# Convolution, bidirectional selective scan, causal attention and top-two expert mixing

A Trainium2 kernel in raw Bass, and a series of changes to it. Each change is traced through the code, then its result is given.

One program runs on all engines in hand-written blocks, and named semaphores such as `m_ready` and `y_done` carry every order between engines. The scan works on eight groups of direction, batch half and step: the tensor engine writes decays, products, states and outputs into PSUM banks, the vector engine scans and multiplies, the scalar engine copies and applies functions, and `gpsimd` prepares scan inputs. Each `unit[u]` collects two 128-column blocks from two `outputs` calls before `gated(u)` reads it. Attention, layer normalisation and a routed mixture of eight experts follow, reusing the same eight banks. The tensor engine's waits keep a bank from being written while another engine still reads it.

## The inputs

The reference program's inputs, by name, type and shape:

~~~text
x: float32 [8, 32, 16, 16]
L0_conv_lin1_w: float32 [32, 32]
L0_conv_lin1_b: float32 [32]
L0_conv_dw_w: float32 [32, 1, 3, 3]
L0_conv_dw_b: float32 [32]
L0_conv_fc_in_w: float32 [32, 32]
L0_conv_mam_in_w: float32 [2, 32, 65]
L0_conv_mam_conv_w: float32 [2, 48, 4]
L0_conv_mam_conv_b: float32 [2, 48]
L0_conv_mam_dt_bias: float32 [2, 1]
L0_conv_mam_A_log: float32 [2, 1]
L0_conv_mam_D: float32 [2, 1]
L0_conv_mam_norm_w: float32 [2, 16]
L0_conv_mam_out_w: float32 [2, 16, 32]
L0_conv_fc_out_w: float32 [32, 32]
L0_conv_bn_g: float32 [32]
L0_conv_bn_b: float32 [32]
L0_conv_conv4_w: float32 [32, 32]
L0_conv_conv4_b: float32 [32]
L1_attn_W_Q: float32 [32, 32]
L1_attn_W_K: float32 [32, 32]
L1_attn_W_V: float32 [32, 32]
L1_ffn_router_w: float32 [32, 8]
L1_ffn_router_b: float32 [8]
L1_ffn_expert_w: float32 [8, 32, 32]
L1_ffn_expert_b: float32 [8, 32]
~~~

## The kernel

This version passes the check below. Parts that the changes do not touch are left out, as marked.

~~~python
from contextlib import ExitStack
import concourse.bass as bass
from concourse import mybir
F32 = mybir.dt.float32
BF16 = mybir.dt.bfloat16
ALU = mybir.AluOpType
ACT = mybir.ActivationFunctionType
AX_X = mybir.AxisListType.X
P = 128
B, C, H, W = 8, 32, 16, 16
L = H * W
BQ = P // C
BH = B // BQ
Q = 128
NC = L // Q
NBLK = BH * NC
N = BH * L
DIRS = 2
DI = 16
TAPS1 = 4
FOLDED = 1
PAD = TAPS1 - 1
HP, WP = H + 2, W + 2
E = 8
EPS = 1e-5
MASKED = -1.0e30
PACKS = {
# ... lines 28 to 43 left out
def program(nc, x_in, pa_in, pb_in, pc_in, pd_in, out):
    ctx = ExitStack()
    with ctx:
        def sb(name, shape, dt=F32):
            return ctx.enter_context(nc.sbuf_tensor(name, shape, dt))
        def sem(name):
            return ctx.enter_context(nc.semaphore(name))
# ... lines 51 to 77 left out
        dt = sb("dt", [P, 32])
        dt_dir = sb("dt_dir", [P, DIRS, NBLK * BQ])
        neg_a = sb("neg_a", [P, 32])
        a_tok = sb("a_tok", [P, 32])
        da = sb("da", [P, 32])
        pfx = sb("pfx", [P, DIRS, BH, BQ, C])
        data1 = sb("data1", [P, 8, BQ, Q])
        lmat = sb("lmat", [P, 8, BQ * Q])
        mmat = sb("mmat", [P, 8, BQ, Q])
        s1t = sb("s1t", [P, DIRS, NBLK, BQ, C])
        yd = sb("yd", [P, DIRS, BH, L])
        wbx = sb("wbx", [P, DIRS, BH, BQ, C])
        hst = sb("hst", [P, DIRS, BH, C])
        cpfx = sb("cpfx", [P, DIRS, BH, Q])
        yg = sb("yg", [P, DIRS, BH, L])
        ysq = sb("ysq", [P, DIRS, BH, L])
        yln = sb("yln", [P, DIRS, BH, L])
        yrs = sb("yrs", [P, DIRS, BH, L])
        yn = sb("yn", [P, DIRS, BH, L])
        out_w = sb("out_w", [P, DIRS, P])
# ... lines 98 to 153 left out
        wtt = sb("wtt", [NC * BQ * E, BH, P])
        mix = lmat[:, :, :].rearrange("p g c -> p (g c)").rearrange("p (k e q c) -> p k e q c", k=NBLK, q=BQ, e=E)
        fin = sb("fin", [P, N])
        banks = ctx.enter_context(nc.psum_tensor("banks", [P, 8, 512], F32))
        bank = [banks[:, i, :] for i in range(8)]
        names = (
            "x_in pa_in pb_in pc_in pd_in stored warmed zeroed ones_ready eps_ready lin1_done lin1_copied "
            "diag_ready conv_part taps_done conv_summed silu_done wc_done wc_copied dt_w_ready proj_w_ready "
            "fold_w_ready dt_done proj_done tap3_ready tapped3 raw_ready centred tapped s1_ready s2_ready "
            "dt_step dt_exp_done dt_log_done dt_ready dt_dir_ready neg_a_ready a_ready da_ready "
            "da_masked cum_done pfx_ready pfxb_done cpfx_ready data1_ready dab_done scanned g_done m_ready "
            "s1t_done s1t_copied wbx_ready h_done h_copied yd_ready y_done yg_ready ysq_ready yms_done "
            "yln_ready yrs_ready yn_ready fold_done out_w_ready mq_ready o_done o_copied bn_stats_done "
            "bn_step bn_avg_done bn_var_ready bn_log bn_rs bn_scale_ready bn_shift_ready conv4_w_ready "
            "shift_done bias_ready conv4_done halved gate_ready x1_ready cen_done cen_ready csq_ready "
            "var_done l1_ready l1r_ready h1_ready q_done q_ready v_done v_copied idz_zeroed bf_ready s_done nmax_ready "
            "hi_ready lo_ready st_done prob_ready o_att_done lden_ready rden_ready o_n_ready t2_ready cen2_done cen2_ready "
            "c2sq_ready var2_done l2_ready l2r_ready h2_ready router_done top1_ready is1_ready rank1_ready "
            "best1_ready pick1_ready rest_ready top2_ready diff_ready is2_ready rank2_ready best2_ready "
            "p2_ready psum2_ready w1_ready w2_ready wfirst_ready pick2_ready wsec_ready w_ready wt_done "
            "wt_copied e_done mix_ready summed last_summed mixed fin_ready".split())
        S = {n: sem(n) for n in names}
        block = ctx.enter_context(nc.Block())
        def blk_of(d, bh, step):
            return NC * bh + (step if d == 0 else NC - 1 - step)
        groups = [(d, bh, step) for d in range(DIRS) for bh in range(BH) for step in range(NC)]
        DT, CUM, HC, PB = 0, 32, 64, 192
# ... lines 181 to 198 left out
        S_BANK = [2, 3, 4, 5, 2, 3, 4, 5]
        ST_BANK = [0, 1, 6, 7, 1, 6, 7, 2]
        O_BANK = [0, 3]
# ... lines 202 to 204 left out
        PE_TAPS = [0, 1, 2, 3]
        DVE_TAPS = [4, 5, 6, 7, 8]
        PROJ_ORDER = [0, 2, 1, 3]
        def blocks(ap):
            return ap.rearrange("p (k q) -> p k q", q=Q)
        def half(ap, bh):
            return ap[:, L * bh:L * bh + L]
        def back(ap):
            n = ap.shape[-1]
            return ap[:, n - 1::-1] if len(ap.shape) == 2 else ap[:, :, n - 1::-1]
        def spread(ap, shape):
            names = "p a b"[:2 * len(ap.shape) - 1]
            parts = names.split()
            return ap.rearrange(f"{' '.join(parts[:-1])} ({parts[-1]} o) -> {' '.join(parts)} o", o=1).to_broadcast(shape)
        @block.sync
        def _(sp):
# ... lines 221 to 224 left out
            for k in range(NBLK):
                sp.wait_ge(S["fin_ready"], k + 1)
                sp.dma_start(out[:, k * Q:(k + 1) * Q], fin[:, k * Q:(k + 1) * Q]).then_inc(S["stored"], 16)
            sp.wait_ge(S["stored"], 16 * NBLK)
        @block.gpsimd
        def _(pool):
            pool.memset(o1p[:, :, :, :], 0.0).then_inc(S["zeroed"], 1)
            pool.memset(o4[:, :, :], 0.0).then_inc(S["zeroed"], 1)
            pool.memset(ones[:, :], 1.0).then_inc(S["ones_ready"], 1)
            pool.memset(ones_k[:, :], 1.0).then_inc(S["ones_ready"], 1)
            pool.wait_ge(S["pa_in"], 16)
            pool.wait_ge(S["pb_in"], 16)
            def steps(i):
                d, bh, step = groups[i]
                k = blk_of(d, bh, step)
                one = packs["ident"] if d == 0 else packs["rev"]
                pool.wait_ge(S["dt_dir_ready"], 1)
                pool.tensor_tensor(data1[:, i, :, :],
                                   one.rearrange("p (o t) -> p o t", o=1).to_broadcast([P, BQ, Q]),
                                   spread(dt_dir[:, d, BQ * k:BQ * k + BQ], [P, BQ, Q]), ALU.mult)\
                    .then_inc(S["data1_ready"], 1)
            def keep(d, bh):
                i = groups.index((d, bh, 0))
                pool.wait_ge(S["scanned"], i + 1)
                pool.wait_ge(S["s1t_copied"], BH * d + bh + 1)
                pool.tensor_tensor(wbx[:, d, bh, :, :], s1t[:, d, blk_of(d, bh, 0), :, :],
                                   spread(lmat[:, i, Q - 1::Q], [P, BQ, C]), ALU.mult).then_inc(S["wbx_ready"], 1)
            def add_tap3(s):
                pool.wait_ge(S["centred"], 3)
                pool.wait_ge(S["tap3_ready"], s)
                if s > 1:
                    pool.wait_ge(S["tapped3"], s - 1)
                pool.tensor_tensor(pre[:, 3, :, 0:L - s], tap3[:, s - 1, :, s:L], pre[:, 3, :, 0:L - s], ALU.add)\
                    .then_inc(S["tapped3"], 1)
# ... lines 259 to 269 left out
            keep(1, 1)
            pool.wait_ge(S["pc_in"], 16)
            pool.memset(idz[:, Q:2 * Q], 0.0).then_inc(S["idz_zeroed"], 1)
            pool.wait_ge(S["idz_zeroed"], 1)
            for k in (0, 2):
                pool.tensor_scalar(idz[:, Q * k:Q * k + Q], packs["ident"], 1.0, None, ALU.mult).then_inc(S["bf_ready"], 1)
            pool.tensor_scalar(caus[:, :], packs["causal"], 1.0, None, ALU.mult).then_inc(S["bf_ready"], 1)
            pool.wait_ge(S["x_in"], 16)
            pool.tensor_scalar(b_half[:, :], packs["conv4_b"], 0.5, None, ALU.mult).then_inc(S["halved"], 1)
            pool.tensor_scalar(x_half[:, :], x4[:, :], 0.5, None, ALU.mult).then_inc(S["halved"], 1)
            for k in range(NC):
                pool.wait_ge(S["mix_ready"], BQ)
                pool.tensor_tensor(mix[:, k, 0:E // 2, :, :], mix[:, k, 0:E // 2, :, :], mix[:, k, E // 2:E, :, :], ALU.add)\
                    .then_inc(S["summed"], 1)
        @block.scalar
        def _(act):
# ... lines 286 to 312 left out
            def raw_copy(n):
                act.wait_ge(S["proj_done"], PROJ_ORDER.index(n) + 1)
                act.activation(raw[:, n - 2, :, :], proj[n], ACT.Copy).then_inc(S["raw_ready"], 1)
            def other_taps(n):
                for s in range(1, TAPS1):
                    col = TAPS1 * n + PAD - s
                    act.activation(tap3[:, s - 1, :, :], raw[:, n - 2, :, :], ACT.Copy,
                                   scale=packs["tap_col"][:, col:col + 1]).then_inc(S["tap3_ready"], 1)
# ... lines 321 to 336 left out
            def silu(n):
# ... lines 338 to 341 left out
                else:
                    if n == 3:
                        act.wait_ge(S["tapped3"], PAD)
                    else:
                        act.wait_ge(S["tapped"], PAD * (n // 2 + 1))
                    src = pre[:, n, :, :]
                act.activation((s1, s2)[g][:, d, :, :], src, ACT.Silu, bias=packs["conv_b"][:, n:n + 1])\
                   .then_inc(S["s2_ready" if g else "s1_ready"], 1)
            def turn_copy(d, bh):
                act.wait_ge(S["s1t_done"], d + 1)
                act.activation(s1t[:, d, NC * bh:NC * bh + NC, :, :].rearrange("p k q c -> p (k q c)"), t_part(d, bh),
                               ACT.Copy).then_inc(S["s1t_copied"], 1)
            def state_copy(d, bh):
                act.wait_ge(S["h_done"], BH * d + bh + 1)
                act.activation(hst[:, d, bh, :], h_ps[:, d, bh, :], ACT.Copy).then_inc(S["h_copied"], 1)
            silu(0)
            silu(1)
# ... lines 359 to 370 left out
            def square(u):
                d, bh = u // BH, u % BH
                act.wait_ge(S["yg_ready"], u + 1)
                act.activation(ysq[:, d, bh, :], yg[:, d, bh, :], ACT.Square).then_inc(S["ysq_ready"], 1)
            def rms(u):
                d, bh = u // BH, u % BH
                act.wait_ge(S["yms_done"], u + 1)
                act.activation(yln[:, d, bh, :], yms[u], ACT.Ln, bias=eps[:, :]).then_inc(S["yln_ready"], 1)
                act.wait_ge(S["yln_ready"], u + 1)
                act.activation(yrs[:, d, bh, :], yln[:, d, bh, :], ACT.Exp, scale=-0.5).then_inc(S["yrs_ready"], 1)
            act.wait_ge(S["eps_ready"], 1)
# ... lines 382 to 413 left out
            def value_copy(bh):
                act.wait_ge(S["v_done"], bh + 1)
                act.activation(val[:, NC * bh:NC * bh + NC, :, :].rearrange("p k q c -> p (k q c)"),
                               bank[6 + bh][:, 0:L], ACT.Copy).then_inc(S["v_copied"], 1)
            def probabilities(b):
                act.wait_ge(S["st_done"], b + 1)
                act.activation(probt[:, b, :], bank[ST_BANK[b]][:, 0:384], ACT.Exp).then_inc(S["prob_ready"], 1)
            def inverse_sums(bh):
                act.wait_ge(S["o_att_done"], bh + 1)
                act.activation(lden[:, bh, :], half(bank[O_BANK[bh]], 1), ACT.Ln).then_inc(S["lden_ready"], 1)
                act.wait_ge(S["lden_ready"], bh + 1)
                act.activation(rden[:, bh, :], lden[:, bh, :], ACT.Exp, scale=-1.0).then_inc(S["rden_ready"], 1)
            def ln2_square(bh):
                act.wait_ge(S["cen2_done"], bh + 1)
                act.activation(c2sq[:, bh, :], cen2_bank[:, 0:L], ACT.Square).then_inc(S["c2sq_ready"], 1)
            def ln2_root(bh):
                act.wait_ge(S["var2_done"], bh + 1)
                act.activation(l2[:, bh, :], router_bank[bh][:, 0:L], ACT.Ln, bias=eps[:, :]).then_inc(S["l2_ready"], 1)
                act.wait_ge(S["l2_ready"], bh + 1)
                act.activation(l2r[:, bh, :], l2[:, bh, :], ACT.Exp, scale=-0.5).then_inc(S["l2r_ready"], 1)
            def second_exp(bh):
                act.wait_ge(S["diff_ready"], bh + 1)
                act.activation(p2[:, bh, :], diff[:, bh, :], ACT.Exp).then_inc(S["p2_ready"], 1)
            def w_copy(bh):
                act.wait_ge(S["wt_done"], bh + 1)
                act.activation(wtt[:, bh, :], wt_bank[bh][0:NC * BQ * E, 0:Q], ACT.Copy)\
                   .then_inc(S["wt_copied"], 1)
            def store_copy(k):
                act.wait_ge(S["mixed"], k + 1)
                act.activation(fin[:, k * Q:(k + 1) * Q], mixed_bank[k % 2][:, 0:Q], ACT.Copy)\
                   .then_inc(S["fin_ready"], 1)
# ... lines 445 to 465 left out
        def _(pe):
            def keep_warm(n, scratch=7):
                for _ in range(n):
                    pe.matmul(bank[scratch][:, :], warm[:, 0:P], warm[:, :], start=True, stop=True)
# ... lines 470 to 477 left out
            pe.matmul(bank[2][:, 0:130], packs["fc_in_t"][0:C, :], packs["mam_in"][0:C, :],
                      start=True, stop=True).then_inc(S["wc_done"], 1)
            pe.wait_ge(S["diag_ready"], len(PE_TAPS))
            for bh in range(BH):
# ... lines 482 to 491 left out
            pe.matmul(bank[6][:, 2 * P:3 * P], packs["wq_t"][0:C, :], packs["wk_t"][0:C, :],
                      start=True, stop=True).then_inc(S["fold_done"], 1)
            keep_warm(5, 7)
            pe.wait_ge(S["dt_w_ready"], 1)
# ... lines 496 to 502 left out
            def project(n):
                pe.wait_ge(S["proj_w_ready"], 1)
                pe.wait_ge(S["wc_copied"], 1)
                if n == 2:
                    pe.wait_ge(S["out_w_ready"], DIRS)
                    pe.wait_ge(S["mq_ready"], 1)
                pe.matmul(proj[n], proj_w[:, n, :, :], o4[:, :, PAD:PAD + L], start=True, stop=True).then_inc(S["proj_done"], 1)
            def project_folded():
                pe.wait_ge(S["fold_w_ready"], 1)
                for k in range(TAPS1):
                    at = k if FOLDED < 2 else 2 * PAD - k
                    mm = pe.matmul(proj[FOLDED], fold_w[:, k, :, :], o4[:, :, at:at + L],
                                   start=(k == 0), stop=(k == TAPS1 - 1))
                mm.then_inc(S["proj_done"], 1)
            def decay_sums():
                pe.wait_ge(S["a_ready"], 1)
                for d in range(DIRS):
                    pe.matmul(cum_ps[:, d, :], packs["tri"][:, P * d:P * d + P],
                              a_tok[:, :].rearrange("p (k d q) -> p d k q", d=DIRS, q=BQ)[:, d, :, :],
                              start=True, stop=True).then_inc(S["cum_done"], 1)
            def transposed(d):
                pe.wait_ge(S["s1_ready"], d + 1)
                pe.wait_ge(S["raw_ready"], d + 1)
                for bh in range(BH):
                    for c in range(NC):
                        mm = pe.transpose(t_part(d, bh)[:, Q * c:Q * c + Q], s1[:, d, bh, Q * c:Q * c + Q], packs["ident"])
                mm.then_inc(S["s1t_done"], 1)
            def decays(i):
                d, bh, step = groups[i]
                k = blk_of(d, bh, step)
                if i == 0:
                    pe.wait_ge(S["da_masked"], 1)
                    pe.wait_ge(S["conv_summed"], 2)
                else:
                    pe.wait_ge(S["scanned"], i)
                for q in range(BQ):
                    col = 8 * k + 4 * d + q
                    mm = pe.transpose(dab_bank[:, Q * q:Q * q + Q],
                                      da[:, col:col + 1].to_broadcast([P, P]),
                                      packs["ident"] if d == 0 else packs["rev"])
                mm.then_inc(S["dab_done"], 1)
            def products(i):
                d, bh, step = groups[i]
                k = blk_of(d, bh, step)
                pe.wait_ge(S["s1_ready"], d + 1)
                pe.wait_ge(S["s2_ready"], d + 1)
                if i:
                    pe.wait_ge(S["m_ready"], i)
                at = slice(Q * (k % NC), Q * (k % NC) + Q)
                for q in range(BQ):
                    r = slice(C * q, C * q + DI)
                    c = s2[r, d, bh, at]
                    mm = pe.matmul(g_ps[:, q, :], s1[r, d, bh, at], c if d == 0 else back(c), start=True, stop=True)
                mm.then_inc(S["g_done"], 1)
            def prefix_rows(d):
                pe.wait_ge(S["pfx_ready"], DIRS * BH)
                if d == 1:
                    pe.wait_ge(S["cpfx_ready"], 1)
                    pe.wait_ge(S["h_copied"], BH)
                for bh in range(BH):
                    mm = pe.transpose(pb_ps[:, bh, :], pfx[:, d, bh, :, :].rearrange("p q c -> p (q c)"),
                                      packs["ident"])
                mm.then_inc(S["pfxb_done"], 1)
            def states(d, bh):
                pe.wait_ge(S["s1t_copied"], BH * d + bh + 1)
                pe.wait_ge(S["wbx_ready"], BH * d + bh + 1)
                pe.wait_ge(S["cpfx_ready"], d + 1)
                if d + bh:
                    pe.wait_ge(S["h_copied"], BH * d + bh)
                k = blk_of(d, bh, 0)
                for q in range(BQ):
                    mm = pe.matmul(h_ps[C * q:C * q + C, d, bh, :], s1t[:, d, k, q, :], wbx[:, d, bh, q, :],
                                   start=True, stop=True)
                mm.then_inc(S["h_done"], 1)
            def outputs(i):
                d, bh, step = groups[i]
                k = blk_of(d, bh, step)
                pe.wait_ge(S["m_ready"], i + 1)
                pe.wait_ge(S["s1t_copied"], BH if i < 2 else BH * DIRS)
                if i >= 4:
                    pe.wait_ge(S["yln_ready"], i // 2 - 1)
                y = [unit[i // 2][C * q:C * q + C, Q * (k % NC):Q * (k % NC) + Q] for q in range(BQ)]
                for q in range(BQ):
                    m = mmat[:, i, q, :]
                    mm = pe.matmul(y[q], s1t[:, d, k, q, :], m if d == 0 else back(m), start=True, stop=(step == 0))
                if step == 1:
                    pe.wait_ge(S["h_copied"], BH * d + bh + 1)
                    pe.wait_ge(S["cpfx_ready"], d + 1)
                    for q in range(BQ):
                        r = slice(C * q, C * q + DI)
                        mm = pe.matmul(y[q], hst[r, d, bh, :], cpfx[r, d, bh, :], start=False, stop=True)
                mm.then_inc(S["y_done"], 1)
            def mean_squares(u):
                d, bh = u // BH, u % BH
                pe.wait_ge(S["ysq_ready"], u + 1)
                pe.matmul(yms[u], packs["mean16"], ysq[:, d, bh, :], start=True, stop=True)\
                  .then_inc(S["yms_done"], 1)
            project(0)
            project(2)
            decay_sums()
            decays(0)
            project_folded()
            transposed(0)
            decays(1)
            prefix_rows(0)
            products(0)
            project(3)
            decays(2)
            products(1)
            outputs(0)
            states(0, 0)
            transposed(1)
            decays(3)
            products(2)
            outputs(1)
            decays(4)
            products(3)
            outputs(2)
            states(0, 1)
            decays(5)
            products(4)
            prefix_rows(1)
            outputs(3)
            mean_squares(0)
            decays(6)
            products(5)
            outputs(4)
            states(1, 0)
            mean_squares(1)
            decays(7)
            products(6)
            outputs(5)
            products(7)
            outputs(6)
            states(1, 1)
            mean_squares(2)
            outputs(7)
            def mixer_out(d, bh):
                pe.wait_ge(S["scanned"], 8)
                pe.wait_ge(S["m_ready"], 8)
                pe.wait_ge(S["out_w_ready"], 2)
                pe.wait_ge(S["yn_ready"], BH * d + bh + 1)
                mm = pe.matmul(o_bank[bh][:, 0:L], out_w[:, d, :], yn[:, d, bh, :], start=(d == 0), stop=(d == 1))
                if d == 1:
                    mm.then_inc(S["o_done"], 1)
            mixer_out(0, 0)
# ... lines 649 to 654 left out
            pe.wait_ge(S["bn_step"], 2)
            pe.matmul(bank[7][:, 0:2], packs["bn_avg"], bn_mv[:, :], start=True, stop=True).then_inc(S["bn_avg_done"], 1)
            keep_warm(5, 6)
            pe.wait_ge(S["bn_shift_ready"], 1)
            pe.matmul(bank[7][:, 2:3], packs["conv4"], bn_v[:, 4:5], start=True, stop=True).then_inc(S["shift_done"], 1)
            pe.wait_ge(S["conv4_w_ready"], 1)
            pe.wait_ge(S["m_ready"], 8)
# ... lines 662 to 675 left out
            def query(bh):
                pe.wait_ge(S["cen_ready"], bh + 1)
                pe.matmul(bank[bh][:, 0:L], mq[:, :], cen[:, bh, :], start=True, stop=True).then_inc(S["q_done"], 1)
            def values(bh):
                pe.wait_ge(S["h1_ready"], bh + 1)
# ... lines 681 to 721 left out
            def less_max(b):
                pe.wait_ge(S["hi_ready"], b // 2 + 1)
                pe.wait_ge(S["lo_ready"], b // 2 + 1)
                st = bank[ST_BANK[b]]
                for part in (nmax_hi, nmax_lo):
                    pe.matmul(st[:, 0:Q], part[:, b, 0:1].to_broadcast([P, P]), idb, start=False, stop=False)
                    mm = pe.matmul(st[:, Q:3 * Q].rearrange("p (k t) -> p k t", t=Q), part[:, b, 1:2].to_broadcast([P, P]), twice,
                                   start=False, stop=part is nmax_lo)
                mm.then_inc(S["st_done"], 1)
            def attend(bh):
                pe.wait_ge(S["v_copied"], bh + 1)
                pe.wait_ge(S["ones_ready"], 2)
                pe.wait_ge(S["prob_ready"], BQ * (bh + 1))
                if bh == 1:
                    pe.wait_ge(S["nmax_ready"], 3 * NC)
                for part in range(2):
                    for k in range(NC):
                        for q in range(BQ):
                            b = BQ * bh + q
                            to = bank[O_BANK[bh]][C * q:C * q + C, L * part + Q * k:L * part + L]
                            by = ones_k[:, :] if part else val[:, NC * bh + k, q, :]
                            mm = pe.matmul(to, by, probt[:, b, 0:L] if k == 0 else probt[:, b, L:3 * Q],
                                           start=(k == 0), stop=(k == 1))
                mm.then_inc(S["o_att_done"], 1)
            def centre2(bh):
                pe.wait_ge(S["t2_ready"], bh + 1)
                if bh == 0:
                    pe.wait_ge(S["nmax_ready"], B)
                else:
                    pe.wait_ge(S["cen2_ready"], 1)
                pe.matmul(cen2_bank[:, 0:L], packs["centre"], t2[:, bh, :], start=True, stop=True).then_inc(S["cen2_done"], 1)
            def variance2(bh):
                pe.wait_ge(S["c2sq_ready"], bh + 1)
                pe.matmul(router_bank[bh][:, 0:L], packs["mean32"], c2sq[:, bh, :], start=True, stop=True)\
                  .then_inc(S["var2_done"], 1)
            def route_bias(bh):
                pe.wait_ge(S["pd_in"], 16)
                pe.wait_ge(S["ones_ready"], 1)
                pe.wait_ge(S["l2r_ready"], bh + 1)
                pe.matmul(router_bank[bh][:, 0:NC * BQ * E], ones[:, :], packs["router_b"][0:1, 0:NC * BQ * E],
                          start=True, stop=False)
            def route(bh):
                pe.wait_ge(S["h2_ready"], bh + 1)
                for c in range(NC):
                    mm = pe.matmul(router_bank[bh][:, BQ * E * c:BQ * E * (c + 1)], h2[:, bh, Q * c:Q * c + Q],
                                   packs["router"], start=False, stop=(c == NC - 1))
                mm.then_inc(S["router_done"], 1)
            def experts(j):
                q, bh = j % BQ, j // BQ
                r = slice(C * q, C * q + C)
                pe.wait_ge(S["h2_ready"], bh + 1)
                if j == 0:
                    pe.wait_ge(S["prob_ready"], B)
                if j >= 4:
                    pe.wait_ge(S["mix_ready"], j - 3)
                for i in range(2):
                    mm = pe.matmul(e_bank[q][:, 256 * i:256 * i + 256], h2[r, bh, Q * i:Q * i + Q],
                                   packs["experts"][r, :], start=True, stop=True)
                mm.then_inc(S["e_done"], 1)
            def weights_turned(bh):
                pe.wait_ge(S["w_ready"], bh + 1)
                pe.wait_ge(S["t2_ready"], BH)
                pe.transpose(wt_bank[bh][0:NC * BQ * E, 0:Q], wtok[:, bh, :, :], packs["ident"])\
                  .then_inc(S["wt_done"], 1)
            def mixed(k):
                bh = k // NC
                o = mixed_bank[k % 2][:, 0:Q]
                pe.wait_ge(S["wt_copied"], bh + 1)
                pe.wait_ge(S["t2_ready"], bh + 1)
                pe.wait_ge(S["cen2_ready"], 2)
                if k >= 2:
                    pe.wait_ge(S["fin_ready"], k - 1)
                r = slice(32 * (k % NC), 32 * (k % NC) + 32)
                pe.matmul(o, packs["experts_b"][r, :], wtt[r, bh, :], start=True, stop=False)
                pe.matmul(o, packs["ident"], t2[:, bh, Q * (k % NC):Q * (k % NC) + Q], start=False, stop=False)
                terms = E // 2
                if bh == 0:
                    pe.wait_ge(S["summed"], k + 1)
                elif k == NBLK - 1:
                    pe.wait_ge(S["last_summed"], 1)
                else:
                    pe.wait_ge(S["mix_ready"], 2 * BQ)
                    terms = E
                for e in range(terms):
                    mm = pe.matmul(o, mix[:, k, e, :, :], packs["ident"], start=False, stop=(e == terms - 1))
                mm.then_inc(S["mixed"], 1)
            query(0)
            query(1)
            for b in range(BQ):
                score_mask(b)
            values(0)
            scores(0)
# ... lines 814 to 824 left out
            score_mask(7)
            scores(1)
            attend(0)
            for b in range(BQ, B):
                turned_mask(b)
            turned_scores(1)
            for b in range(BQ, B):
                less_max(b)
            centre2(0)
            attend(1)
            variance2(0)
            route_bias(0)
            centre2(1)
            route(0)
            keep_warm(2, 2)
            variance2(1)
            experts(0)
            experts(1)
            route_bias(1)
            experts(2)
            route(1)
            experts(3)
            keep_warm(4, 3)
            weights_turned(0)
            experts(4)
            experts(5)
            experts(6)
            experts(7)
            mixed(0)
            mixed(1)
            weights_turned(1)
            mixed(2)
            mixed(3)
        @block.vector
        def _(dve):
            dve.memset(warm[:, :], 0.0).then_inc(S["warmed"], 1)
            dve.memset(eps[:, :], EPS).then_inc(S["eps_ready"], 1)
            dve.wait_ge(S["pa_in"], 16)
            for t in PE_TAPS:
                dve.tensor_scalar(diag[:, t, :], packs["ident"], packs["dw"][:, t:t + 1], None, ALU.mult)\
                   .then_inc(S["diag_ready"], 1)
            steps = 0
            for i, t in enumerate(DVE_TAPS):
                for bh in range(BH):
# ... lines 869 to 874 left out
                    else:
                        dve.wait_ge(S["taps_done"], steps - 1)
                        dve.scalar_tensor_tensor(to, win, packs["dw"][:, t:t + 1],
                                                 conv[:, (i + 1) % 2, bh, :].rearrange("p (h w) -> p h w", h=H),
                                                 ALU.mult, ALU.add).then_inc(S["taps_done"], 1)
                    steps += 1
            for bh in range(BH):
                dve.wait_ge(S["conv_part"], bh + 1)
                dve.wait_ge(S["taps_done"], steps - 1 + bh)
                dve.tensor_tensor(convs[:, bh, :], conv_bank[bh][:, 0:L],
                                  conv[:, (len(DVE_TAPS) + 1) % 2, bh, :], ALU.add).then_inc(S["conv_summed"], 1)
            dve.wait_ge(S["pb_in"], 16)
            dve.wait_ge(S["wc_copied"], 1)
# ... lines 888 to 901 left out
            dve.wait_ge(S["dt_done"], 1)
            dve.tensor_tensor(dt_raw[:, :], dt_ps, packs["dt_bias"], ALU.add).then_inc(S["dt_step"], 1)
            dve.wait_ge(S["dt_step"], 1)
            dve.scalar_tensor_tensor(dt_neg[:, :], dt_raw[:, :], -1.0, dt_raw[:, :], ALU.mult, ALU.min).then_inc(S["dt_step"], 1)
# ... lines 906 to 921 left out
            def tap(n, s):
                if s == 1:
                    dve.wait_ge(S["centred"], n // 2 + 1)
                else:
                    dve.wait_ge(S["tapped"], PAD * (n // 2) + s - 1)
                if n == 2:
                    dve.wait_ge(S["raw_ready"], 1)
# ... lines 929 to 931 left out
                dve.scalar_tensor_tensor(pre[:, n, :, to], src[:, :, of], packs["tap_col"][:, col:col + 1],
                                         pre[:, n, :, to], ALU.mult, ALU.add).then_inc(S["tapped"], 1)
            def scan(i):
                dve.wait_ge(S["dab_done"], i + 1)
                dve.wait_ge(S["data1_ready"], i + 1)
                dve.tensor_tensor_scan(lmat[:, i, :], dab_bank, data1[:, i, :, :].rearrange("p q t -> p (q t)"), 0.0,
                                       ALU.mult, ALU.add).then_inc(S["scanned"], 1)
            def times(i):
                dve.wait_ge(S["g_done"], i + 1)
# ... lines 941 to 944 left out
            def prefix(d):
                dve.wait_ge(S["pfxb_done"], d + 1)
                c1 = 1 if d == 0 else 0
                dve.wait_ge(S["s2_ready"], d + 1)
                dve.tensor_tensor(cpfx[:, d, :, :], pb_ps,
                                  s2[:, d, :, Q * c1:Q * c1 + Q], ALU.mult).then_inc(S["cpfx_ready"], 1)
            def gated(u):
                d, bh = u // BH, u % BH
                dve.wait_ge(S["y_done"], 2 * (u + 1))
                dve.scalar_tensor_tensor(yd[:, d, bh, :], s1[:, d, bh, :], packs["skip_d"][:, d:d + 1],
                                         unit[u], ALU.mult, ALU.add).then_inc(S["yd_ready"], 1)
                dve.wait_ge(S["yd_ready"], u + 1)
                dve.tensor_tensor(yg[:, d, bh, :], yd[:, d, bh, :], s2[:, d, bh, :], ALU.mult)\
                   .then_inc(S["yg_ready"], 1)
            def normed(u):
                d, bh = u // BH, u % BH
                dve.wait_ge(S["yrs_ready"], u + 1)
                dve.tensor_tensor(yn[:, d, bh, :], yg[:, d, bh, :], yrs[:, d, bh, :], ALU.mult)\
                   .then_inc(S["yn_ready"], 1)
            tap(0, 1)
            tap(0, 2)
            tap(0, 3)
# ... lines 967 to 1011 left out
            dve.scalar_tensor_tensor(bn_v[:, 4:5], bn_m[:, 0:1], bn_v[:, 3:4], packs["bn_b"], ALU.mult, ALU.subtract)\
               .then_inc(S["bn_shift_ready"], 1)
            dve.tensor_scalar(conv4_w[:, :], packs["conv4"], bn_v[:, 3:4], None, ALU.mult).then_inc(S["conv4_w_ready"], 1)
            dve.wait_ge(S["shift_done"], 1)
            dve.wait_ge(S["halved"], 1)
# ... lines 1017 to 1044 left out
            def residual(bh):
                dve.wait_ge(S["rden_ready"], bh + 1)
                dve.tensor_tensor(o_n[:, bh, :], half(bank[O_BANK[bh]], 0), rden[:, bh, :], ALU.mult).then_inc(S["o_n_ready"], 1)
                dve.wait_ge(S["o_n_ready"], bh + 1)
                dve.tensor_tensor(t2[:, bh, :], o_n[:, bh, :], x1[:, bh, :], ALU.add).then_inc(S["t2_ready"], 1)
            def ln2_centred(bh):
                dve.wait_ge(S["c2sq_ready"], bh + 1)
                dve.tensor_copy(cen2[:, bh, :], cen2_bank[:, 0:L]).then_inc(S["cen2_ready"], 1)
            def ln2_scale(bh):
                dve.wait_ge(S["l2r_ready"], bh + 1)
                dve.wait_ge(S["cen2_ready"], bh + 1)
                dve.tensor_tensor(h2[:, bh, :], cen2[:, bh, :], l2r[:, bh, :], ALU.mult).then_inc(S["h2_ready"], 1)
# ... lines 1057 to 1059 left out
            def find_top1(bh):
                dve.wait_ge(S["router_done"], bh + 1)
                dve.tensor_reduce(top1[:, bh, :], logits[bh], AX_X, ALU.max).then_inc(S["top1_ready"], 1)
            def find_is1(bh):
                dve.wait_ge(S["top1_ready"], bh + 1)
                dve.tensor_tensor(is1[:, bh, :, :], logits[bh], over(top1, bh), ALU.is_equal)\
                   .then_inc(S["is1_ready"], 1)
            def find_rank1(bh):
                dve.wait_ge(S["is1_ready"], bh + 1)
                dve.tensor_tensor(rank1[:, bh, :, :], is1[:, bh, :, :], rank, ALU.mult).then_inc(S["rank1_ready"], 1)
            def find_best1(bh):
                dve.wait_ge(S["rank1_ready"], bh + 1)
                dve.tensor_reduce(best1[:, bh, :], rank1[:, bh, :, :], AX_X, ALU.max).then_inc(S["best1_ready"], 1)
            def find_pick1(bh):
                dve.wait_ge(S["best1_ready"], bh + 1)
                dve.tensor_tensor(pick1[:, bh, :, :], rank1[:, bh, :, :], over(best1, bh), ALU.is_equal)\
                   .then_inc(S["pick1_ready"], 1)
            def find_rest(bh):
                dve.wait_ge(S["pick1_ready"], bh + 1)
                dve.scalar_tensor_tensor(rest[:, bh, :, :], pick1[:, bh, :, :], MASKED, logits[bh],
                                         ALU.mult, ALU.add).then_inc(S["rest_ready"], 1)
            def find_top2(bh):
                dve.wait_ge(S["rest_ready"], bh + 1)
                dve.tensor_reduce(top2[:, bh, :], rest[:, bh, :, :], AX_X, ALU.max).then_inc(S["top2_ready"], 1)
            def find_is2(bh):
                dve.wait_ge(S["top2_ready"], bh + 1)
                dve.tensor_tensor(diff[:, bh, :], top2[:, bh, :], top1[:, bh, :], ALU.subtract).then_inc(S["diff_ready"], 1)
                dve.tensor_tensor(is2[:, bh, :, :], rest[:, bh, :, :], over(top2, bh), ALU.is_equal)\
                   .then_inc(S["is2_ready"], 1)
            def find_rank2(bh):
                dve.wait_ge(S["is2_ready"], bh + 1)
                dve.tensor_tensor(rank2[:, bh, :, :], is2[:, bh, :, :], rank, ALU.mult).then_inc(S["rank2_ready"], 1)
            def find_best2(bh):
                dve.wait_ge(S["rank2_ready"], bh + 1)
                dve.tensor_reduce(best2[:, bh, :], rank2[:, bh, :, :], AX_X, ALU.max).then_inc(S["best2_ready"], 1)
            def find_psum2(bh):
                dve.wait_ge(S["p2_ready"], bh + 1)
                dve.tensor_scalar(psum2[:, bh, :], p2[:, bh, :], 1.0, None, ALU.add).then_inc(S["psum2_ready"], 1)
            def find_w1(bh):
                dve.wait_ge(S["psum2_ready"], bh + 1)
                dve.reciprocal(w1[:, bh, :], psum2[:, bh, :]).then_inc(S["w1_ready"], 1)
            def find_w2(bh):
                dve.wait_ge(S["w1_ready"], bh + 1)
                dve.tensor_tensor(w2[:, bh, :], w1[:, bh, :], p2[:, bh, :], ALU.mult).then_inc(S["w2_ready"], 1)
                dve.tensor_tensor(wfirst[:, bh, :, :], pick1[:, bh, :, :], over(w1, bh), ALU.mult)\
                   .then_inc(S["wfirst_ready"], 1)
            def find_pick2(bh):
                dve.wait_ge(S["best2_ready"], bh + 1)
                dve.tensor_tensor(pick2[:, bh, :, :], rank2[:, bh, :, :], over(best2, bh), ALU.is_equal)\
                   .then_inc(S["pick2_ready"], 1)
            def find_second(bh):
                dve.wait_ge(S["pick2_ready"], bh + 1)
                dve.wait_ge(S["w2_ready"], bh + 1)
                dve.tensor_tensor(wsec[:, bh, :, :], pick2[:, bh, :, :], over(w2, bh), ALU.mult).then_inc(S["wsec_ready"], 1)
            def find_weights(bh):
                dve.wait_ge(S["wsec_ready"], bh + 1)
                dve.wait_ge(S["wfirst_ready"], bh + 1)
                dve.tensor_tensor(wtok[:, bh, :, :], wsec[:, bh, :, :], wfirst[:, bh, :, :], ALU.add).then_inc(S["w_ready"], 1)
            def weighted(q, blks):
                bh = blks[0] // NC
# ... lines 1120 to 1123 left out
                dve.tensor_tensor(mix[:, blks[0]:blks[0] + n, :, q, :],
                                  e_bank[q][:, :].rearrange("p (k e c) -> p k e c", k=NC, e=E)[:, c0:c0 + n, :, :],
                                  w4[:, c0:c0 + n, q, :].rearrange("p k (e o) -> p k e o", o=1).to_broadcast([P, n, E, C]),
                                  ALU.mult).then_inc(S["mix_ready"], 1)
            for p in range(B // 2):
                row_max(p)
# ... lines 1130 to 1172 left out
            for k in (2, 3):
                for q in range(BQ):
                    weighted(q, [k])
            dve.wait_ge(S["mix_ready"], 3 * BQ)
            dve.tensor_tensor(mix[:, 3, 0:E // 2, :, :], mix[:, 3, 0:E // 2, :, :], mix[:, 3, E // 2:E, :, :], ALU.add)\
               .then_inc(S["last_summed"], 1)
def pack_inputs(inp):
# ... lines 1180 to 1185 left out
    def rep(a):
        return np.tile(a.reshape(C, -1), (BQ, 1))
# ... lines 1188 to 1193 left out
    def top(a):
        o = np.zeros((P, a.shape[1]), f)
        o[:C] = a
        return o
# ... lines 1198 to 1208 left out
    v["fc_in_t"] = top(np.tile(get("fc_in_w").T, (1, BQ)))
# ... lines 1210 to 1222 left out
    v["taps"] = np.tile(taps[FOLDED // 2, FOLDED % 2].reshape(1, -1), (P, 1))
    v["tap_col"] = np.tile(taps.transpose(3, 0, 1, 2).reshape(C, 16), (BQ, 1))
    v["conv_b"] = conv_b.reshape(P, 4)
    v["mask4"] = (img[:, None] == np.arange(BQ)[None]).astype(f)
    per_unit = lambda a: np.tile(np.broadcast_to(a.reshape(1, DIRS, 1), (NBLK, DIRS, BQ)).reshape(1, -1), (P, 1))
# ... lines 1228 to 1240 left out
    v["fc_out"] = top(np.tile(get("fc_out_w"), (1, BQ)))
# ... lines 1242 to 1250 left out
    v["wq_t"] = top(np.tile(g["L1_attn_W_Q"].T, (1, BQ)))
    v["wk_t"] = top(np.tile(g["L1_attn_W_K"].T, (1, BQ)))
# ... lines 1253 to 1256 left out
    v["router_b"] = np.tile(g["L1_ffn_router_b"].reshape(1, E), (P, 16))
    v["experts"] = np.tile(g["L1_ffn_expert_w"].transpose(1, 0, 2).reshape(C, E * C), (BQ, 1))
# ... lines 1259 to 1261 left out
    v["experts_b"] = np.tile(eb.reshape(BQ * E, P), (BQ, 1))
    v["rank"] = np.tile((E - np.arange(E, dtype=f)).reshape(1, E), (P, 16))
# ... lines 1264 to 1270 left out
def kernel(**inputs):
# ... lines 1272 to 1277 left out
    args = [nc.dram_tensor(f"in_{n}", a.shape, _mybir.dt.float32, kind="ExternalInput").ap()
            for n, a in arrays.items()]
    out = nc.dram_tensor("out_0", (P, N), _mybir.dt.float32, kind="ExternalOutput").ap()
# ... lines 1281 to 1285 left out
~~~

## The check

Each version is built for the chip and then run in the instruction-level simulator with its race detector on. The run must end, and the outputs must be finite and agree with the reference within bounds. A version can fail by a data race (a PSUM bank conflict among them), a semaphore race, a deadlock, NaN or inf, wrong values, a read of memory that it has not written, or a refusal by the build. The simulator fills memory that was never written with NaN and refuses most reads of bytes that still belong to an earlier tile.

## Change 1, to the kernel above

~~~diff
--- before.py
+++ after.py
@@ -85,7 +85,7 @@
         lmat = sb("lmat", [P, 8, BQ * Q])
         mmat = sb("mmat", [P, 8, BQ, Q])
         s1t = sb("s1t", [P, DIRS, NBLK, BQ, C])
-        yd = sb("yd", [P, DIRS, BH, L])
+        skip_w = sb("skip_w", [P, DIRS, P])
         wbx = sb("wbx", [P, DIRS, BH, BQ, C])
         hst = sb("hst", [P, DIRS, BH, C])
         cpfx = sb("cpfx", [P, DIRS, BH, Q])
@@ -162,7 +162,7 @@
             "fold_w_ready dt_done proj_done tap3_ready tapped3 raw_ready centred tapped s1_ready s2_ready "
             "dt_step dt_exp_done dt_log_done dt_ready dt_dir_ready neg_a_ready a_ready da_ready "
             "da_masked cum_done pfx_ready pfxb_done cpfx_ready data1_ready dab_done scanned g_done m_ready "
-            "s1t_done s1t_copied wbx_ready h_done h_copied yd_ready y_done yg_ready ysq_ready yms_done "
+            "s1t_done s1t_copied wbx_ready h_done h_copied skip_ready y_done yg_ready ysq_ready yms_done "
             "yln_ready yrs_ready yn_ready fold_done out_w_ready mq_ready o_done o_copied bn_stats_done "
             "bn_step bn_avg_done bn_var_ready bn_log bn_rs bn_scale_ready bn_shift_ready conv4_w_ready "
             "shift_done bias_ready conv4_done halved gate_ready x1_ready cen_done cen_ready csq_ready "
@@ -234,6 +234,9 @@
             pool.memset(ones_k[:, :], 1.0).then_inc(S["ones_ready"], 1)
             pool.wait_ge(S["pa_in"], 16)
             pool.wait_ge(S["pb_in"], 16)
+            for d in range(DIRS):
+                pool.tensor_scalar(skip_w[:, d, :], packs["ident"], packs["skip_d"][:, d:d + 1], None, ALU.mult)\
+                    .then_inc(S["skip_ready"], 1)
             def steps(i):
                 d, bh, step = groups[i]
                 k = blk_of(d, bh, step)
@@ -527,6 +530,17 @@
                     for c in range(NC):
                         mm = pe.transpose(t_part(d, bh)[:, Q * c:Q * c + Q], s1[:, d, bh, Q * c:Q * c + Q], packs["ident"])
                 mm.then_inc(S["s1t_done"], 1)
+            def skipped(i):
+                d, bh, step = groups[i]
+                k, u = blk_of(d, bh, step), i // 2
+                pe.wait_ge(S["skip_ready"], d + 1)
+                pe.wait_ge(S["s1t_copied"], BH if u == 0 else BH * DIRS)
+                if u >= 2:
+                    pe.wait_ge(S["yln_ready"], u - 1)
+                at = slice(Q * (k % NC), Q * (k % NC) + Q)
+                for q in range(BQ):
+                    r = slice(C * q, C * q + C)
+                    pe.matmul(unit[u][r, at], skip_w[r, d, r], s1[r, d, bh, at], start=True, stop=False)
             def decays(i):
                 d, bh, step = groups[i]
                 k = blk_of(d, bh, step)
@@ -578,13 +592,11 @@
                 d, bh, step = groups[i]
                 k = blk_of(d, bh, step)
                 pe.wait_ge(S["m_ready"], i + 1)
-                pe.wait_ge(S["s1t_copied"], BH if i < 2 else BH * DIRS)
-                if i >= 4:
-                    pe.wait_ge(S["yln_ready"], i // 2 - 1)
+                pe.wait_ge(S["s1t_copied"], BH * d + bh + 1)
                 y = [unit[i // 2][C * q:C * q + C, Q * (k % NC):Q * (k % NC) + Q] for q in range(BQ)]
                 for q in range(BQ):
                     m = mmat[:, i, q, :]
-                    mm = pe.matmul(y[q], s1t[:, d, k, q, :], m if d == 0 else back(m), start=True, stop=(step == 0))
+                    mm = pe.matmul(y[q], s1t[:, d, k, q, :], m if d == 0 else back(m), start=False, stop=(step == 0))
                 if step == 1:
                     pe.wait_ge(S["h_copied"], BH * d + bh + 1)
                     pe.wait_ge(S["cpfx_ready"], d + 1)
@@ -608,34 +620,42 @@
             products(0)
             project(3)
             decays(2)
+            skipped(0)
             products(1)
             outputs(0)
             states(0, 0)
             transposed(1)
             decays(3)
             products(2)
+            skipped(1)
             outputs(1)
             decays(4)
             products(3)
+            skipped(2)
             outputs(2)
             states(0, 1)
             decays(5)
             products(4)
             prefix_rows(1)
+            skipped(3)
             outputs(3)
             mean_squares(0)
             decays(6)
             products(5)
+            skipped(4)
             outputs(4)
             states(1, 0)
             mean_squares(1)
             decays(7)
             products(6)
+            skipped(5)
             outputs(5)
             products(7)
+            skipped(6)
             outputs(6)
             states(1, 1)
             mean_squares(2)
+            skipped(7)
             outputs(7)
             def mixer_out(d, bh):
                 pe.wait_ge(S["scanned"], 8)
@@ -951,10 +971,7 @@
             def gated(u):
                 d, bh = u // BH, u % BH
                 dve.wait_ge(S["y_done"], 2 * (u + 1))
-                dve.scalar_tensor_tensor(yd[:, d, bh, :], s1[:, d, bh, :], packs["skip_d"][:, d:d + 1],
-                                         unit[u], ALU.mult, ALU.add).then_inc(S["yd_ready"], 1)
-                dve.wait_ge(S["yd_ready"], u + 1)
-                dve.tensor_tensor(yg[:, d, bh, :], yd[:, d, bh, :], s2[:, d, bh, :], ALU.mult)\
+                dve.tensor_tensor(yg[:, d, bh, :], unit[u], s2[:, d, bh, :], ALU.mult)\
                    .then_inc(S["yg_ready"], 1)
             def normed(u):
                 d, bh = u // BH, u % BH
~~~

The change moves the skip product from `gated` into accumulating matmuls, `skipped(i)`, which open each block of `unit[u]` with a diagonal `skip_w` so that `outputs(i)` adds to it. Two things are to be checked: whether each `start=True` in `skipped` clears no sum still open in its bank, and whether the waits in `skipped` cover everything that `outputs` formerly waited for before writing `unit[u]`.

Each matmul in `skipped` writes rows `slice(C * q, C * q + C)`, one 32-partition quadrant. The Trainium skill's page "PSUM — Partial Sum Buffer" says such a start clears the written bits of the whole bank in that quadrant and keeps the data. `skipped(1)` to `skipped(7)` stand directly before their `outputs`, so the unit's other block is finished or unopened. Between `skipped(0)` and `outputs(0)` comes `products(1)`. Its `g_ps` spans 4 × 128 floats, and `products(2)` already ran while `unit[0]` held a live block, so the banks differ. No open sum is cleared.

`outputs` formerly waited for `m_ready`, `s1t_copied` at 2 or 4, and `yln_ready` at `i // 2 - 1`. `skipped` repeats the last two with equal counts. `m_ready` guards `mmat`, which `outputs` reads and where its wait stays; before `skipped(1)` to `skipped(6)`, `products(i + 1)` has waited for the same count anyway. `skipped(0)` now waits for `s1t_copied` 2 ahead of `products(1)`, and those copies wait for `s1t_done` 1, which `transposed(0)` raised earlier. From unit 2 on, `yln_ready` at `u - 1` also follows `gated(u - 2)` through `yg_ready`, `ysq_ready` and `yms_done`. `skip_ready` covers `skip_w`, and `transposed(d)` had waited for `s1`.

Verdict: it passes the check.

Result: the version passed the check.

## Change 2, on top of change 1

~~~diff
--- before.py
+++ after.py
@@ -642,7 +642,7 @@
             mean_squares(0)
             decays(6)
             products(5)
-            skipped(4)
+            skipped(2)
             outputs(4)
             states(1, 0)
             mean_squares(1)
~~~

The change replaces the call `skipped(4)`, issued just before `outputs(4)`, by a second call of `skipped(2)`. Two things are to be checked: whether the block of `unit[2]` that `outputs(4)` accumulates into has been opened with its own skip term, and whether `unit[1]` keeps its finished sums, with no unordered write, until `gated(1)` has read them.

`outputs(4)` is direction 1, half 0, step 0, and adds into the second block of `unit[2]` with `start=False`. The call before it is now `skipped(2)`, where `i // 2` is 1, so its four `start=True` matmuls go to the first block of `unit[1]`. Nothing opens that block of `unit[2]`, and it ends without its skip term.

`outputs(3)` finished `unit[1]` and raised `y_done` to 4, which lets the vector engine run `gated(1)`, a read of all of `unit[1]`. After `outputs(3)` the tensor engine waits for `ysq_ready` 1, `scanned` 6, `s1_ready` 2, `s2_ready` 2, `m_ready` 5, `skip_ready` 1 and `s1t_copied` 4. `scan(5)` and `times(4)`, which raise `scanned` to 6 and `m_ready` to 5, come before `gated(1)` in the vector engine's program. `gated` raises only `yg_ready`, and its second count reaches the tensor engine through `ysq_ready` 2, first awaited in `mean_squares(1)`, issued later.

The repeated `skipped(2)` therefore writes the bank that `gated(1)` is reading, with no wait on that read between them. This race is met during the run.

Verdict: it fails with a data race.

Result: the version failed with a data race.

~~~text
PsumBankConflict: PSUM bank conflict (core 0): PE WRITE(banks) and the earlier DVE READ(banks) both use PSUM bank 1, partitions 0-31, and nothing orders them: the earlier instruction is DVE instruction #51 and engine PE is only synchronized with DVE instructions through #50. Two engines may not access one 2048-byte PSUM bank within the same 32-partition quadrant at the same time, reads included and whether or not their bytes overlap (here partitions 0-127 on DVE and 0-31 on PE): the bank is one single-ported RAM per partition and the hardware does not arbitrate. On trn2 the NEFF runs to completion and NRT reports TRAINIUM_NC_ERROR_TYPE_PSUM_COLLISION (NRT_EXEC_COMPLETED_WITH_ERR, code 1004), a colliding read can return corrupted data and a colliding Activation or DVE write is mostly dropped; measured for every pairing of a PE write, an Activation read or write and a DVE read or write in one block, clean across quadrants and across banks. Order the two with a semaphore wait, or put them on different banks. (neuron-cc's scheduler fences such pairs, in a pass concourse does not run; Tile serializes the accesses to each PSUM bank.)
[cut]
~~~

## Change 3, on top of change 1

~~~diff
--- before.py
+++ after.py
@@ -620,7 +620,6 @@
             products(0)
             project(3)
             decays(2)
-            skipped(0)
             products(1)
             outputs(0)
             states(0, 0)
~~~

The change removes the call `skipped(0)`, so `outputs(0)` is the first of the scan's output matmuls to write `unit[0]`. Two things are to be checked: whether the block of `unit[0]` written with `start=False` by `outputs(0)` ends as the skip term plus the scan output, and whether the remaining `s1t_copied` wait orders that write after the scalar engine's reads of the bank.

`outputs(0)` writes its block with `start=False`, and `skipped(0)` was the only call that put `skip_w` times `s1` there. `skipped(1)` opens the other block, columns 128 to 255. Where the written bits are clear, the block holds the scan output alone; where they are set, it holds that plus older data. The skip term is absent both ways.

`skipped(0)` reads no `s1t`, yet waited for `s1t_copied` at `BH`, which is 2: that kept the write behind the bank reads of `turn_copy(0, 0)` and `turn_copy(0, 1)`, one increment each. `outputs(0)` waits for `BH * d + bh + 1`, which is 1, so one copy satisfies it. The tensor engine's other waits since `transposed(0)`, among them `scanned` 2 and `m_ready` 1, are not raised by `turn_copy`.

So `outputs(0)` can write while `turn_copy(0, 1)` reads the same bank and quadrants. Disjoint columns do not help, since each bank in a partition is one RAM. The race is met before any value is compared.

Verdict: it fails with a data race.

Result: the version failed with a data race.

~~~text
PsumBankConflict: PSUM bank conflict (core 0): PE WRITE(banks) and the earlier Activation READ(banks) both use PSUM bank 6, partitions 0-31, and nothing orders them: the earlier instruction is Activation instruction #21 and engine PE is only synchronized with Activation instructions through #20. Two engines may not access one 2048-byte PSUM bank within the same 32-partition quadrant at the same time, reads included and whether or not their bytes overlap (here partitions 0-127 on Activation and 0-31 on PE): the bank is one single-ported RAM per partition and the hardware does not arbitrate. On trn2 the NEFF runs to completion and NRT reports TRAINIUM_NC_ERROR_TYPE_PSUM_COLLISION (NRT_EXEC_COMPLETED_WITH_ERR, code 1004), a colliding read can return corrupted data and a colliding Activation or DVE write is mostly dropped; measured for every pairing of a PE write, an Activation read or write and a DVE read or write in one block, clean across quadrants and across banks. Order the two with a semaphore wait, or put them on different banks. (neuron-cc's scheduler fences such pairs, in a pass concourse does not run; Tile serializes the accesses to each PSUM bank.)
[cut]
~~~

## Change 4, to the kernel above

~~~diff
--- before.py
+++ after.py
@@ -780,28 +780,30 @@
                 mm.then_inc(S["e_done"], 1)
             def weights_turned(bh):
                 pe.wait_ge(S["w_ready"], bh + 1)
-                pe.wait_ge(S["t2_ready"], BH)
+                if bh:
+                    pe.wait_ge(S["wt_copied"], 1)
                 pe.transpose(wt_bank[bh][0:NC * BQ * E, 0:Q], wtok[:, bh, :, :], packs["ident"])\
                   .then_inc(S["wt_done"], 1)
-            def mixed(k):
+            def mixed_head(k):
                 bh = k // NC
                 o = mixed_bank[k % 2][:, 0:Q]
-                pe.wait_ge(S["wt_copied"], bh + 1)
                 pe.wait_ge(S["t2_ready"], bh + 1)
                 pe.wait_ge(S["cen2_ready"], 2)
+                if k == 1:
+                    pe.wait_ge(S["rest_ready"], BH)
                 if k >= 2:
                     pe.wait_ge(S["fin_ready"], k - 1)
+                pe.matmul(o, packs["ident"], t2[:, bh, Q * (k % NC):Q * (k % NC) + Q], start=True, stop=False)
+                pe.wait_ge(S["wt_copied"], bh + 1)
                 r = slice(32 * (k % NC), 32 * (k % NC) + 32)
-                pe.matmul(o, packs["experts_b"][r, :], wtt[r, bh, :], start=True, stop=False)
-                pe.matmul(o, packs["ident"], t2[:, bh, Q * (k % NC):Q * (k % NC) + Q], start=False, stop=False)
-                terms = E // 2
-                if bh == 0:
-                    pe.wait_ge(S["summed"], k + 1)
-                elif k == NBLK - 1:
+                pe.matmul(o, packs["experts_b"][r, :], wtt[r, bh, :], start=False, stop=False)
+            def mixed(k):
+                o = mixed_bank[k % 2][:, 0:Q]
+                if k == NBLK - 1:
                     pe.wait_ge(S["last_summed"], 1)
                 else:
-                    pe.wait_ge(S["mix_ready"], 2 * BQ)
-                    terms = E
+                    pe.wait_ge(S["mix_ready"], BQ if k < NC else 2 * BQ)
+                terms = E // 2 if k == NBLK - 1 else E
                 for e in range(terms):
                     mm = pe.matmul(o, mix[:, k, e, :, :], packs["ident"], start=False, stop=(e == terms - 1))
                 mm.then_inc(S["mixed"], 1)
@@ -831,28 +833,37 @@
             for b in range(BQ, B):
                 less_max(b)
             centre2(0)
+            pe.wait_ge(S["o_n_ready"], 1)
+            keep_warm(2, 0)
+            variance2(0)
             attend(1)
-            variance2(0)
             route_bias(0)
-            centre2(1)
             route(0)
-            keep_warm(2, 2)
-            variance2(1)
             experts(0)
             experts(1)
+            keep_warm(2, 0)
+            centre2(1)
+            experts(2)
+            experts(3)
+            variance2(1)
+            pe.wait_ge(S["o_n_ready"], 2)
+            keep_warm(4, 3)
             route_bias(1)
-            experts(2)
             route(1)
-            experts(3)
-            keep_warm(4, 3)
             weights_turned(0)
+            keep_warm(12, 3)
             experts(4)
             experts(5)
             experts(6)
             experts(7)
+            mixed_head(0)
             mixed(0)
+            mixed_head(1)
             mixed(1)
             weights_turned(1)
+            mixed_head(2)
+            mixed_head(3)
+            keep_warm(1, 3)
             mixed(2)
             mixed(3)
         @block.vector
@@ -951,10 +962,7 @@
             def gated(u):
                 d, bh = u // BH, u % BH
                 dve.wait_ge(S["y_done"], 2 * (u + 1))
-                dve.scalar_tensor_tensor(yd[:, d, bh, :], s1[:, d, bh, :], packs["skip_d"][:, d:d + 1],
-                                         unit[u], ALU.mult, ALU.add).then_inc(S["yd_ready"], 1)
-                dve.wait_ge(S["yd_ready"], u + 1)
-                dve.tensor_tensor(yg[:, d, bh, :], yd[:, d, bh, :], s2[:, d, bh, :], ALU.mult)\
+                dve.tensor_tensor(yg[:, d, bh, :], unit[u], s2[:, d, bh, :], ALU.mult)\
                    .then_inc(S["yg_ready"], 1)
             def normed(u):
                 d, bh = u // BH, u % BH
~~~

The change reorders the tensor engine's tail, splits `mixed` into `mixed_head` and `mixed`, alters which `mix` terms are summed there, and makes `gated` multiply `unit[u]` by `s2` directly. Two things are to be checked: whether `unit[u]` already contains the `skip_d` term when `gated` reads it, and whether `mixed` counts each expert once, ordered against the `gpsimd` in-place additions to `mix`.

`outputs` opens each block with the scan product alone, and the removed `scalar_tensor_tensor` was what added `packs["skip_d"]` times `s1`. `gated` now works without that term. `gpsimd` still adds the upper half of `mix[:, k]` into the lower for k = 0 and 1, while `mixed(k)` waits for `mix_ready` 4 and sums eight terms. Experts 4 to 7 can count twice, unordered against the addition.

A third place comes earlier. `weights_turned(0)` reads `wtok` and the identity, yet waited for `t2_ready` 2, which frees the bank `residual(1)` reads, `bank[O_BANK[1]]`. Its target `wt_bank[0]` therefore lies in bank 3. The transpose raises `wt_done` to 1, and the scalar engine's `w_copy(0)` reads that bank. Next on the tensor engine is `keep_warm(12, 3)`: twelve matmuls over all 512 columns of bank 3, without a wait.

`wt_copied` 1 is first awaited in `mixed_head(0)`, so these writes race with the read. `mixed(0)` runs behind that wait, so this collision precedes the `mix` fault and the comparison.

Verdict: it fails with a data race.

Result: the version failed with a data race.

~~~text
PsumBankConflict: PSUM bank conflict (core 0): Activation READ(banks) and the earlier PE WRITE(banks) both use PSUM bank 3, partitions 0-31, and nothing orders them: the earlier instruction is PE instruction #363 and engine Activation is only synchronized with PE instructions through #351. Two engines may not access one 2048-byte PSUM bank within the same 32-partition quadrant at the same time, reads included and whether or not their bytes overlap (here partitions 0-127 on PE and 0-63 on Activation): the bank is one single-ported RAM per partition and the hardware does not arbitrate. On trn2 the NEFF runs to completion and NRT reports TRAINIUM_NC_ERROR_TYPE_PSUM_COLLISION (NRT_EXEC_COMPLETED_WITH_ERR, code 1004), a colliding read can return corrupted data and a colliding Activation or DVE write is mostly dropped; measured for every pairing of a PE write, an Activation read or write and a DVE read or write in one block, clean across quadrants and across banks. Order the two with a semaphore wait, or put them on different banks. (neuron-cc's scheduler fences such pairs, in a pass concourse does not run; Tile serializes the accesses to each PSUM bank.)
[cut]
~~~

## Change 5, on top of change 1

~~~diff
--- before.py
+++ after.py
@@ -537,10 +537,7 @@
                 pe.wait_ge(S["s1t_copied"], BH if u == 0 else BH * DIRS)
                 if u >= 2:
                     pe.wait_ge(S["yln_ready"], u - 1)
-                at = slice(Q * (k % NC), Q * (k % NC) + Q)
-                for q in range(BQ):
-                    r = slice(C * q, C * q + C)
-                    pe.matmul(unit[u][r, at], skip_w[r, d, r], s1[r, d, bh, at], start=True, stop=False)
+                pe.matmul(unit[u], skip_w[:, d, :], s1[:, d, bh, :], start=True, stop=False)
             def decays(i):
                 d, bh, step = groups[i]
                 k = blk_of(d, bh, step)
~~~

The change replaces the four 32-row matmuls per block in `skipped` by one full-width matmul that writes all of `unit[u]` on each call. Two things are to be checked: whether the sums that a unit's first `outputs` call leaves in `unit[u]` survive its second `skipped` call, and whether contracting `skip_w[:, d, :]` over all 128 rows gives the same skip term as the four sub-blocks.

`skipped` runs twice per unit, once for each step, and each call now writes all 256 columns of `unit[u]` with `start=True`. The order for unit 0 is `skipped(0)`, `outputs(0)`, `skipped(1)`, `outputs(1)`; the other units follow the same order. The Trainium skill's page "TensorE: Matmul & The Clock Gate" states that matmuls complete in program order. `outputs(0)` adds its scan product into columns 0 to 127. `skipped(1)` then overwrites these columns with the skip term, and `outputs(1)` adds only into columns 128 to 255. For direction 1 the step-0 block is columns 128 to 255, lost in the same way.

`skip_w[:, d, :]` is `packs["ident"]` scaled per row by `skip_d`, so all 128 rows give the same diagonal term as the four sub-blocks. `gated(u)` waits for `y_done` at `2 * (u + 1)`, behind both steps, so no reader is overtaken.

Every unit therefore reaches `gated` with half its columns holding the skip term and no scan output, and the values are wrong.

Verdict: it gives wrong values.

Result: the version gave wrong values.

~~~text
output 0 (8, 32, 16, 16): relative error 5.042e-02 (under 2e-2 is asked for); farthest at (7, 5, 12, 12): 1.0293867588043213 for 3.322417736053467
~~~

## Change 6, on top of change 1

~~~diff
--- before.py
+++ after.py
@@ -572,7 +572,6 @@
                 pe.wait_ge(S["pfx_ready"], DIRS * BH)
                 if d == 1:
                     pe.wait_ge(S["cpfx_ready"], 1)
-                    pe.wait_ge(S["h_copied"], BH)
                 for bh in range(BH):
                     mm = pe.transpose(pb_ps[:, bh, :], pfx[:, d, bh, :, :].rearrange("p q c -> p (q c)"),
                                       packs["ident"])
@@ -580,9 +579,6 @@
             def states(d, bh):
                 pe.wait_ge(S["s1t_copied"], BH * d + bh + 1)
                 pe.wait_ge(S["wbx_ready"], BH * d + bh + 1)
-                pe.wait_ge(S["cpfx_ready"], d + 1)
-                if d + bh:
-                    pe.wait_ge(S["h_copied"], BH * d + bh)
                 k = blk_of(d, bh, 0)
                 for q in range(BQ):
                     mm = pe.matmul(h_ps[C * q:C * q + C, d, bh, :], s1t[:, d, k, q, :], wbx[:, d, bh, q, :],
@@ -607,42 +603,44 @@
             def mean_squares(u):
                 d, bh = u // BH, u % BH
                 pe.wait_ge(S["ysq_ready"], u + 1)
+                if u < 2:
+                    pe.wait_ge(S["tapped"], 2 * PAD)
+                else:
+                    pe.wait_ge(S["yln_ready"], u - 1)
                 pe.matmul(yms[u], packs["mean16"], ysq[:, d, bh, :], start=True, stop=True)\
                   .then_inc(S["yms_done"], 1)
             project(0)
             project(2)
             decay_sums()
             decays(0)
+            decays(1)
             project_folded()
-            transposed(0)
-            decays(1)
             prefix_rows(0)
             products(0)
+            transposed(0)
+            products(1)
             project(3)
             decays(2)
             skipped(0)
-            products(1)
             outputs(0)
             states(0, 0)
-            transposed(1)
             decays(3)
             products(2)
+            outputs(1)
             skipped(1)
-            outputs(1)
             decays(4)
             products(3)
-            skipped(2)
             outputs(2)
             states(0, 1)
+            transposed(1)
+            prefix_rows(1)
             decays(5)
             products(4)
-            prefix_rows(1)
-            skipped(3)
             outputs(3)
             mean_squares(0)
+            skipped(2)
             decays(6)
             products(5)
-            skipped(4)
             outputs(4)
             states(1, 0)
             mean_squares(1)
~~~

The change reorders the scan's tensor-engine calls, drops some `skipped` calls, removes waits from `prefix_rows` and `states`, and adds waits to `mean_squares`. Two things are to be checked: whether every block of `unit[u]` is opened by its own `skipped` before its `outputs` accumulates, and whether writes to `pb_ps` and `h_ps` stay ordered against other engines' accesses without the `h_copied` and `cpfx_ready` waits.

`skipped(1)` now follows `outputs(1)`, `skipped(2)` follows `outputs(3)`, and `skipped(3)` and `skipped(4)` are gone. `outputs(1)` to `outputs(4)` add into blocks that their skip term has not opened, and the late `skipped(1)` overwrites a finished block.

`HC, PB` are 64 and 192. `h_ps` needs 2 × 2 × 32 = 128 columns and ends where the 256 columns of `pb_ps` begin, so both lie in one bank. After `pfxb_done` 1 the vector engine's `prefix(0)` reads `pb_ps` and raises `cpfx_ready`. `states(0, 0)` writes `h_ps`, now waiting only for `s1t_copied` 1 and `wbx_ready` 1, and the latter is raised by `keep` on `gpsimd`. Since `prefix_rows(0)` the tensor engine has also waited for `m_ready` 1, `scanned` 2, `skip_ready` 1 and `s1t_copied` 2, none of them raised by `prefix(0)`, but `cpfx_ready` is first awaited in `outputs(1)`, behind `states(0, 0)`.

The `h_ps` write is unordered against the read in `prefix(0)`, in all four quadrants. It is issued before `outputs(1)` and `skipped(1)`, so this race is met first.

Verdict: it fails with a data race.

Result: the version failed with a data race.

~~~text
PsumBankConflict: PSUM bank conflict (core 0): PE WRITE(banks) and the earlier DVE READ(banks) both use PSUM bank 7, partitions 0-31, and nothing orders them: the earlier instruction is DVE instruction #40 and engine PE is only synchronized with DVE instructions through #39. Two engines may not access one 2048-byte PSUM bank within the same 32-partition quadrant at the same time, reads included and whether or not their bytes overlap (here partitions 0-127 on DVE and 0-31 on PE): the bank is one single-ported RAM per partition and the hardware does not arbitrate. On trn2 the NEFF runs to completion and NRT reports TRAINIUM_NC_ERROR_TYPE_PSUM_COLLISION (NRT_EXEC_COMPLETED_WITH_ERR, code 1004), a colliding read can return corrupted data and a colliding Activation or DVE write is mostly dropped; measured for every pairing of a PE write, an Activation read or write and a DVE read or write in one block, clean across quadrants and across banks. Order the two with a semaphore wait, or put them on different banks. (neuron-cc's scheduler fences such pairs, in a pass concourse does not run; Tile serializes the accesses to each PSUM bank.)
[cut]
~~~

## Change 7, on top of change 1

~~~diff
--- before.py
+++ after.py
@@ -642,16 +642,13 @@
             mean_squares(0)
             decays(6)
             products(5)
-            skipped(4)
             outputs(4)
             states(1, 0)
             mean_squares(1)
             decays(7)
             products(6)
-            skipped(5)
             outputs(5)
             products(7)
-            skipped(6)
             outputs(6)
             states(1, 1)
             mean_squares(2)
~~~

The change removes the calls `skipped(4)`, `skipped(5)` and `skipped(6)`, leaving their `outputs` calls in place. Two things are to be checked: whether the blocks of `unit[2]` and `unit[3]` that `outputs(4)` to `outputs(6)` write with `start=False` hold the skip term and nothing stale beforehand, and whether those writes remain ordered after the `yln_ready` reads that `skipped` waited for.

`outputs(4)` and `outputs(5)` fill the two blocks of `unit[2]`, and `outputs(6)` the second block of `unit[3]`, all with `start=False`. Of direction 1 only `skipped(7)` remains, and it opens the first block of `unit[3]`. Three blocks therefore never receive `skip_w` times `s1`, whatever their written bits hold.

`skipped(4)` read neither `yln` nor `yms`; its wait for `yln_ready` at `u - 1`, which is 1, kept the write to the bank of `unit[2]` behind `rms(0)`. There the scalar engine's `ACT.Ln` reads `yms[0]` and then raises `yln_ready`. Now `mean_squares(0)` raises `yms_done` to 1 and releases that read. The tensor engine goes on through `scanned` 6 in `decays(6)` and `m_ready` 5 in `products(5)` to `outputs(4)`, which waits for `m_ready` 5 and `s1t_copied` 3. `rms` raises none of these.

The writes of `outputs(4)` and the read of `yms[0]` can thus meet in one bank and quadrant, where separate columns give no protection. The race arises during the run, ahead of any comparison of values.

Verdict: it fails with a data race.

Result: the version failed with a data race.

~~~text
PsumBankConflict: PSUM bank conflict (core 0): Activation READ(banks) and the earlier PE WRITE(banks) both use PSUM bank 6, partitions 0-31, and nothing orders them: the earlier instruction is PE instruction #154 and engine Activation is only synchronized with PE instructions through #145. Two engines may not access one 2048-byte PSUM bank within the same 32-partition quadrant at the same time, reads included and whether or not their bytes overlap (here partitions 0-31 on PE and 0-127 on Activation): the bank is one single-ported RAM per partition and the hardware does not arbitrate. On trn2 the NEFF runs to completion and NRT reports TRAINIUM_NC_ERROR_TYPE_PSUM_COLLISION (NRT_EXEC_COMPLETED_WITH_ERR, code 1004), a colliding read can return corrupted data and a colliding Activation or DVE write is mostly dropped; measured for every pairing of a PE write, an Activation read or write and a DVE read or write in one block, clean across quadrants and across banks. Order the two with a semaphore wait, or put them on different banks. (neuron-cc's scheduler fences such pairs, in a pass concourse does not run; Tile serializes the accesses to each PSUM bank.)
[cut]
~~~
